# A change to a kernel

A Trainium2 kernel in Tile for eight cores. Each change is traced through the code before it is run; then its result is given, and at the end why.

## The inputs

From the reference program:

~~~python
kernel_name = 'mk_hybrid_d1_jaxref_r8_9f1d19'
~~~

The reference program's inputs, by name, type and shape, before any split over the cores:

~~~text
L0_attn_a_x: bfloat16 [4, 512, 256]
L0_attn_a_Wq: bfloat16 [256, 256]
L0_attn_a_bq: bfloat16 [256]
L0_attn_a_Wk: bfloat16 [256, 256]
L0_attn_a_bk: bfloat16 [256]
L0_attn_a_Wv: bfloat16 [256, 256]
L0_attn_a_bv: bfloat16 [256]
L0_attn_a_Wo: bfloat16 [256, 256]
L0_attn_a_bo: bfloat16 [256]
L0_attn_b_Wv: bfloat16 [256, 256]
L0_attn_b_Wg: bfloat16 [256, 256]
L0_attn_b_bg: bfloat16 [256]
L0_attn_b_Wq: bfloat16 [256, 256]
L0_attn_b_bq: bfloat16 [256]
L0_attn_b_Wo: bfloat16 [256, 256]
L0_ffn_W1: bfloat16 [1024, 256]
L0_ffn_W2: bfloat16 [256, 1024]
L0_ffn_W3: bfloat16 [1024, 256]
~~~

## The kernel

This version passes the check below.

~~~python
import numpy as np
import ml_dtypes
import concourse.bass as bass
import concourse.tile as tile
from concourse import mybir
BF = mybir.dt.bfloat16
F32 = mybir.dt.float32
ACT = mybir.ActivationFunctionType
OP = mybir.AluOpType
AX = mybir.AxisListType
GROUP = [list(range(8))]
EPS = 1e-5
DECAY = 0.95
def input_shard_spec():
    eight = ("core_a", "core_b", "hbm")
    return {
        "L0_attn_a_x": (("core_a", "core_b"), None, None),
        "L0_ffn_W1": (eight, None),
        "L0_ffn_W2": (eight, None),
        "L0_ffn_W3": (eight, None),
    }
def _consts():
    ident = np.eye(128, dtype=np.float32)
    had = np.ones((1, 1), dtype=np.float32)
    for _ in range(7):
        had = np.block([[had, had], [had, -had]])
    masks = np.zeros((128, 4), np.float32)
    for p in range(128):
        masks[p, (p % 64) // 16] = 1.0
    cb = np.concatenate([ident, masks, had], axis=1).astype(ml_dtypes.bfloat16)
    dyn = np.zeros((8, 128, 136), np.float32)
    a = DECAY ** 128
    for r in range(8):
        if r % 2 == 1:
            dyn[r, :, :128] = DECAY ** np.arange(1, 129)
        else:
            dyn[r, :, 128 + r] = a
            dyn[r, :, 128 + r + 1] = 1.0
    return cb, dyn.astype(ml_dtypes.bfloat16)
def kernel(tc, ins, outs):
    nc = tc.nc
    out = outs[0]
    cb_np, dyn_np = _consts()
    cb_d = nc.inline_tensor(cb_np, "cb_const")
    dyn_d = nc.inline_tensor(dyn_np, "dyn_const")
    g = lambda k: ins["L0_" + k]
    x = g("attn_a_x")
    from contextlib import ExitStack
    ET = mybir.EngineType
    with ExitStack() as st:
        st.enter_context(tc.manual_schedule(engines={ET.PE, ET.Activation, ET.DVE, ET.Pool}))
        W = st.enter_context(tc.tile_pool(name="w", bufs=1))
        D = st.enter_context(tc.tile_pool(name="d", bufs=2))
        PS = st.enter_context(tc.tile_pool(name="ps", bufs=2, space=bass.MemoryType.PSUM))
        PM = st.enter_context(tc.tile_pool(name="pm", bufs=1, space=bass.MemoryType.PSUM))
        def wt(name, shape, dt=BF):
            return W.tile(shape, dt, name=name)
        xall = wt("xall", [128, 4, 256])
        wn = {}
        for k in ("attn_a_Wk", "attn_a_Wq", "attn_a_Wv", "attn_a_Wo"):
            wn[k] = wt(k, [128, 2, 256])
        cb = wt("cb", [128, 260])
        w1s = wt("w1s", [128, 256])
        w3s = wt("w3s", [128, 256])
        w2s = wt("w2s", [32, 1024])
        bvb = wt("bvb", [128, 256])
        bob = wt("bob", [128, 256])
        xown = wt("xown", [128, 2, 256])
        dyn = wt("dyn", [128, 136])
        def ld(eng, t, src):
            eng.dma_start(out=t, in_=src)
        osplit = lambda k: g(k).rearrange("(o p) i -> p o i", p=128)
        row = lambda k: g(k).rearrange("(o c) -> o c", o=1).broadcast_to([128, 256])
        ld(nc.sync, xall[:, 0:2, :], x[0, 0:256, :].rearrange("(t p) c -> p t c", p=128))
        ld(nc.scalar, xall[:, 2:4, :], x[0, 256:512, :].rearrange("(t p) c -> p t c", p=128))
        ld(nc.sync, cb[:], cb_d[:, :])
        ld(nc.scalar, wn["attn_a_Wk"][:], osplit("attn_a_Wk"))
        ld(nc.sync, wn["attn_a_Wq"][:], osplit("attn_a_Wq"))
        ld(nc.sync, wn["attn_a_Wv"][:], osplit("attn_a_Wv"))
        bcol = {}
        with nc.allow_non_contiguous_dma(reason="bias columns"):
            for k in ("attn_a_bk", "attn_a_bq", "attn_b_bg", "attn_b_bq"):
                bcol[k] = wt(k, [128, 2])
                ld(nc.gpsimd if "attn_a" in k else nc.sync, bcol[k][:], g(k).rearrange("(m p) -> p m", p=128))
        ld(nc.sync, w1s[:], g("ffn_W1")[:, :])
        ld(nc.sync, w3s[:], g("ffn_W3")[:, :])
        ld(nc.sync, w2s[:], g("ffn_W2")[:, :])
        ld(nc.sync, bvb[:], row("attn_a_bv"))
        pid_sp = nc.sync.partition_id()
        xv = x[0].rearrange("(i h p) c -> h p i c", h=2, p=128)
        ld(nc.sync, xown[:], xv[bass.ds(pid_sp % 2, 1)].rearrange("o p i c -> (o p) i c"))
        ld(nc.sync, dyn[:], dyn_d[bass.ds(pid_sp, 1)].rearrange("o p k -> (o p) k"))
        ld(nc.sync, wn["attn_a_Wo"][:], osplit("attn_a_Wo"))
        ld(nc.sync, bob[:], row("attn_a_bo"))
        wb = {}
        for k in ("attn_b_Wg", "attn_b_Wv", "attn_b_Wq", "attn_b_Wo"):
            wb[k] = wt(k, [128, 2, 256])
            ld(nc.sync, wb[k][:], g(k).rearrange("(k p) m -> p k m", p=128))
        ident = cb[:, 0:128]
        masks = cb[:, 128:132]
        had = cb[:, 132:260]
        powt = dyn[:, 0:128]
        selb = dyn[:, 128:136]
        mhalf = wt("mhalf", [128, 4], F32)
        zt = wt("zt", [128, 512])
        nc.vector.memset(zt[:], 0.0)
        nc.vector.memset(mhalf[:], -0.5)
        junk = wt("junk", [128, 1], F32)
        nc.scalar.activation(junk[:], mhalf[:, 0:1], ACT.Exp)
        bst = [wt("bst%d" % i, [128, 4, 9], F32) for i in range(3)]
        for b in bst:
            nc.vector.memset(b[:, :, 6:8], 0.0)
            nc.vector.memset(b[:, :, 8:9], 256.0 * EPS)
        vaug = wt("vaug", [128, 4, 16, 17])
        nc.vector.memset(vaug[:, :, :, 16:17], 1.0)
        dec = wt("dec", [128, 128], F32)
        nc.vector.memset(dec[:], DECAY)
        prev = (nc.vector.partition_id() // 2) * 2
        def warm(p, n):
            for _ in range(n):
                nc.tensor.matmul(p, zt[:, 0:128], zt[:, 0:p.shape[-1]], start=True, stop=True)
        steps, rings, nwarm = {}, {"mm": 3, "s": 2, "o": 1}, [0]
        def op(name, eng, dur, deps, fn, alloc=(), mode=0):
            assert name not in steps, name
            steps[name] = (eng, dur, [d for d in deps if d is not None], fn, list(alloc), mode)
        def pre_warm(t):
            if nwarm[0]:
                warm(t[:].rearrange("p a b -> p (a b)")[:, 0:512] if len(t.shape) == 3 else t[:], nwarm[0])
                nwarm[0] = 0
        def mmt(dt=F32):
            t = PM.tile([128, 512], F32, name="mm", tag="mm", bufs=3)
            pre_warm(t)
            return t[:] if dt == F32 else t[:].bitcast(dt)
        def ot():
            t = PM.tile([128, 512], F32, name="o", tag="o", bufs=1)
            pre_warm(t)
            return t[:]
        def st2(dt=F32):
            t = PS.tile([128, 2, 512], F32, name="s", tag="s")
            pre_warm(t)
            return [t[:, k, :] if dt == F32 else t[:, k, :].bitcast(dt) for k in range(2)]
        def acc(c):
            return (mmt() if c == 0 else ot())[:, 0:256]
        def tmp(c, dt=F32, n=1):
            if c == 0:
                return [mmt(dt) for _ in range(n)]
            return st2(dt)[0:n]
        T = {}
        def cp(eng, o_, i_):
            (nc.scalar.copy if eng == "A" else nc.vector.tensor_copy)(o_, i_)
        wT = {}
        def w_tr(k, eng, deps, ring="mm"):
            wT[k] = wt(k + "T", [128, 2, 256])
            def a():
                T[k] = (mmt(BF) if ring == "mm" else st2(BF)[0])[:, 0:512].rearrange("p (i o) -> p i o", i=2)
                for o in range(2):
                    for i in range(2):
                        nc.tensor.transpose(T[k][:, i, o * 128:(o + 1) * 128], wn[k][:, o, i * 128:(i + 1) * 128], ident)
            op(k, "P", 0.27, deps, a, [(ring, k + "c")])
            op(k + "c", eng, 0.48 if eng == "A" else 0.33, [k], lambda: cp(eng, wT[k][:], T[k]))
            return k + "c"
        xnT = wt("xnT", [128, 2, 512])
        kT = wt("kT", [128, 2, 512])
        qm = wt("qm", [128, 2, 2, 4, 128])
        mv1 = [wt("mv1%d" % i, [128, 2], F32) for i in range(4)]
        rs1 = [wt("rs1%d" % i, [128, 1], F32) for i in range(4)]
        xn1 = wt("xn1", [128, 4, 256])
        def stats(t):
            def a():
                nc.vector.bn_stats(bst[0][:, t, 0:6], xall[:, t, :])
                nc.vector.bn_aggr(mv1[t][:], bst[0][:, t, :])
            op("sta%d" % t, "V", 0.54, ["x%d" % (t // 2)], a)
        def xnorm(t):
            op("rs%d" % t, "G", 0.5, ["sta%d" % t],
               lambda: nc.gpsimd.tensor_tensor(rs1[t][:], mv1[t][:, 1:2], mhalf[:, 0:1], OP.pow))
            op("xn%d" % t, "V", 0.26, ["rs%d" % t],
               lambda: nc.vector.tensor_scalar(xn1[:, t, :], xall[:, t, :], mv1[t][:, 0:1], rs1[t][:], OP.subtract, OP.mult))
        def xtr(hh, eng):
            n = "xt%d" % hh
            def a():
                T[n] = mmt(BF)[:, 0:512].rearrange("p (k t q) -> p k t q", k=2, t=2)
                for t in range(2):
                    for k in range(2):
                        nc.tensor.transpose(T[n][:, k, t, :], xn1[:, 2 * hh + t, k * 128:(k + 1) * 128], ident)
            op(n, "P", 0.27, ["xn%d" % (2 * hh), "xn%d" % (2 * hh + 1), "cb"], a, [("mm", n + "c")])
            op(n + "c", eng, 0.48 if eng == "A" else 0.33, [n],
               lambda: cp(eng, xnT[:, :, hh * 256:(hh + 1) * 256], T[n].rearrange("p k t q -> p k (t q)")))
        def kproj(hh, m, eng):
            n = "K%d%d" % (hh, m)
            def a():
                T[n] = mmt()[:, 0:256]
                for k in range(2):
                    nc.tensor.matmul(T[n], wT["attn_a_Wk"][:, k, m * 128:(m + 1) * 128], xnT[:, k, hh * 256:(hh + 1) * 256], start=(k == 0), stop=(k == 1))
            def b():
                o_, bk = kT[:, m, hh * 256:(hh + 1) * 256], bcol["attn_a_bk"][:, m:m + 1]
                if eng == "A":
                    nc.scalar.activation(o_, T[n], ACT.Identity, bias=bk)
                else:
                    nc.vector.tensor_scalar(o_, T[n], bk, None, OP.add)
            op(n, "P", 0.27, ["attn_a_Wkc", "xt%dc" % hh], a, [("mm", n + "c")])
            op(n + "c", eng, 0.37, [n], b)
        def qproj(hh, m):
            n = "Q%d%d" % (hh, m)
            def a():
                T[n] = mmt()[:, 0:128]
                for k in range(2):
                    rhs = xnT[:, k, hh * 256:(hh + 1) * 256].rearrange("p (h q) -> p h q", h=2)[:, bass.ds(par, 1)].rearrange("p o q -> p (o q)")
                    nc.tensor.matmul(T[n], wT["attn_a_Wq"][:, k, m * 128:(m + 1) * 128], rhs, start=(k == 0), stop=(k == 1))
            def b():
                nc.vector.scalar_tensor_tensor(qm[:, hh, m], T[n].unsqueeze(1).broadcast_to([128, 4, 128]), bcol["attn_a_bq"][:, m:m + 1],
                                               masks.unsqueeze(2).broadcast_to([128, 4, 128]), OP.add, OP.mult)
            op(n, "P", 0.14, ["attn_a_Wqc", "xt%dc" % hh], a, [("mm", n + "c")])
            op(n + "c", "V", 0.62, [n], b)
        def vproj(t):
            n = "V%d" % t
            def a():
                T[n] = mmt()[:, 0:256]
                for k in range(2):
                    nc.tensor.matmul(T[n], xnT[:, k, t * 128:(t + 1) * 128], wT["attn_a_Wv"][:, k, :], start=(k == 0), stop=(k == 1))
            def b():
                nc.vector.tensor_tensor(vaug[:, t, :, 0:16], T[n].rearrange("p (h d) -> p h d", h=16), bvb[:].rearrange("p (h d) -> p h d", h=16), OP.add)
            op(n, "P", 0.27, ["attn_a_Wvc", "xt%dc" % (t // 2)], a, [("mm", n + "c")])
            op(n + "c", "V", 0.34, [n], b)
        oo, S, P_ = {}, {}, {}
        U = [(i, m, 2 * kp + kk) for i in range(2) for kp in range(2) for m in range(2) for kk in range(2)]
        def att_alloc(i):
            def a():
                oo[i] = PM.tile([128, 512], F32, name="o", tag="o", bufs=1)[:, 0:272].rearrange("p (h d) -> p h d", h=16)
                nc.vector.memset(oo[i], 0.0)
            op("ms%d" % i, "V", 0.3, [], a, [("o", "on%d" % i)])
        def att_unit(n):
            i, m, kt = U[n]
            def sc():
                S[n] = PS.tile([128, 2, 512], F32, name="s", tag="s")
                for b in range(2):
                    nc.tensor.matmul(S[n][:, b, :], kT[64 * b:64 * b + 64, m, kt * 128:(kt + 1) * 128],
                                     qm[64 * b:64 * b + 64, i, m].rearrange("p e q -> p (e q)"), start=True, stop=True)
            def ex():
                P_[n] = D.tile([128, 2, 4, 128], BF, name="pt", tag="pt", bufs=6)
                nc.scalar.activation(P_[n][:].rearrange("p a e q -> p (a e q)"), S[n][:].rearrange("p a b -> p (a b)"), ACT.Exp, scale=0.25)
            def av():
                for b in range(2):
                    for e in range(4):
                        h = m * 8 + b * 4 + e
                        nc.tensor.matmul(oo[i][:, h, :], P_[n][:, b, e, :], vaug[:, kt, h, :],
                                         start=False, stop=True, skip_group_check=True)
            op("S%d" % n, "P", 0.27, ["K%d%dc" % (kt // 2, m), "Q%d%dc" % (i, m)], sc, [("s", "E%d" % n)], 1)
            op("E%d" % n, "A", 0.91, ["S%d" % n] + (["E%d" % (n - 1)] if n else []), ex)
            op("AV%d" % n, "P", 0.31, ["E%d" % n, "V%dc" % kt, "ms%d" % i], av)
        wsend = wt("wsend", [128, 4, 128])
        wall = wt("wall", [128, 8, 512])
        w2send = wt("w2send", [128, 256])
        w2h = wt("w2h", [128, 8, 256])
        def gather(dst, src):
            with tc.collective(replica_groups=GROUP, shared_outs=[dst[:]], sems=1) as cc:
                (recv,) = cc.sems
                inc = cc.remote_dma_broadcast_einops(dst[:], src, remote_sem=recv, repeat="R p f -> S p R f")
                cc.wait_inc(recv, inc, acquire=[dst[:]])
        fw = [wt("fw%d" % i, [128, 8, 32], BF if i == 3 else F32) for i in range(4)]
        def prep_w13():
            def a():
                T["w13"] = mmt(BF)[:, 0:512].rearrange("p (a b) -> p a b", a=4)
                for n, w in enumerate((w1s, w3s)):
                    for k in range(2):
                        nc.tensor.transpose(T["w13"][:, n * 2 + k, :], w[:, k * 128:(k + 1) * 128], ident)
            op("w13", "P", 0.27, ["w13d"], a, [("mm", "w13c")])
            op("w13c", "V", 0.33, ["w13"], lambda: nc.vector.tensor_copy(out=wsend[:], in_=T["w13"]))
            op("w13s", "G", 0.4, ["w13c"], lambda: gather(wall, wsend[:].rearrange("p a b -> p (a b)")))
            op("wall", "Z", 3.6, ["w13s"], lambda: None)
        def prep_w2():
            def a():
                T["w2"] = mmt(BF)[:, 0:256].rearrange("p (j d) -> p j d", j=8)
                for j in range(8):
                    nc.tensor.transpose(T["w2"][:, j, :], w2s[:, j * 128:(j + 1) * 128], ident[0:32, 0:32])
            op("w2", "P", 0.3, ["w13d"], a, [("mm", "w2c")])
            op("w2c", "V", 0.33, ["w2"], lambda: nc.vector.tensor_copy(out=fw[0][:], in_=T["w2"]))
            last = "w2c"
            for i, lvl in enumerate((1, 2, 4)):
                def f(i=i, lvl=lvl):
                    s4 = fw[i][:].rearrange("p a d -> p (a d)").rearrange("p (a two b) -> p a two b", two=2, b=lvl * 32)
                    d4 = fw[i + 1][:].rearrange("p a d -> p (a d)").rearrange("p (a two b) -> p a two b", two=2, b=lvl * 32)
                    nc.gpsimd.tensor_tensor(d4[:, :, 0], s4[:, :, 0], s4[:, :, 1], OP.add)
                    nc.gpsimd.tensor_tensor(d4[:, :, 1], s4[:, :, 0], s4[:, :, 1], OP.subtract)
                op("fw%d" % i, "G", 0.82, [last], f)
                last = "fw%d" % i
            def b():
                T["w2h"] = mmt()[:, 0:256]
                nc.tensor.matmul(T["w2h"], had, fw[3][:].rearrange("p j d -> p (j d)"), start=True, stop=True)
            op("w2h", "P", 0.14, [last], b, [("mm", "w2hc")])
            op("w2hc", "V", 0.33, ["w2h"], lambda: nc.vector.tensor_scalar(w2send[:], T["w2h"], 1.0 / 32.0, None, OP.mult))
            op("w2s", "G", 0.4, ["w2hc", "w13s"], lambda: gather(w2h, w2send[:]))
            op("w2all", "Z", 2.2, ["w2s", "wall"], lambda: None)
        def w13(n, k, j):
            return wall[:, j, (n * 2 + k) * 128:(n * 2 + k + 1) * 128]
        def w2j(j):
            return w2h[:, :, j * 32:(j + 1) * 32]
        lfrecv = [wt("lfr%d" % i, [128, 8, 2 + i], F32) for i in range(2)]
        bad = wt("bad", [128, 2, 16], F32)
        fsum = wt("fsum", [128, 1])
        flag = wt("flag", [1, 1], mybir.dt.int32)
        pre = wt("pre", [128, 2], F32)
        prt = wt("prt", [128, 2, 8], F32)
        hb = wt("hb", [128, 2, 2], F32)
        wos = wt("wos", [128, 2, 256])
        every = [wt("every%d" % i, [128, 8, 256]) for i in range(2)]
        def prep_b():
            nc.gpsimd.tensor_scalar(hb[:, 0], bcol["attn_b_bg"][:], 0.5, 0.0, OP.mult, OP.add)
            nc.gpsimd.tensor_scalar(hb[:, 1], bcol["attn_b_bq"][:], 0.5, 0.0, OP.mult, OP.add)
            nc.gpsimd.tensor_scalar(wos[:], wb["attn_b_Wo"][:], 0.25 * (1.0 - DECAY), 0.0, OP.mult, OP.add)
        def dt_(c, name, shape, dt=BF):
            return D.tile(shape, dt, name=name, tag=name + str(c))
        X = [{}, {}]
        def ln(c, n, src):
            x_, b, q = X[c], bst[1 + c], "%d%s" % (c, n)
            ev = "V" if q == "0a" else "A"
            def bn():
                nc.vector.bn_stats(b[:, 0, 0:6], x_["y"])
            def ba():
                x_["mv"] = dt_(c, "mv", [128, 2], F32)
                nc.vector.bn_aggr(x_["mv"][:], b[:, 0, :])
            def pw():
                x_["rs"] = dt_(c, "rs", [128, 1], F32)
                nc.gpsimd.tensor_tensor(x_["rs"][:], x_["mv"][:, 1:2], mhalf[:, 0:1], OP.pow)
            def xc():
                x_["xc"] = dt_(c, "xc", [128, 256])
                nc.vector.tensor_scalar(x_["xc"][:], x_["y"], x_["mv"][:, 0:1], None, OP.subtract)
            def xr():
                x_["xr"] = dt_(c, "xr", [128, 256])
                cp(ev, x_["xr"][:], x_["y"])
            def dg():
                x_["dg"] = dt_(c, "dg", [128, 128])
                nc.vector.tensor_scalar(x_["dg"][:], ident, x_["rs"][:], None, OP.mult)
            def tr():
                x_["p"] = tmp(c)[0][:, 0:256].rearrange("p (k q) -> p k q", k=2)
                for k in range(2):
                    nc.tensor.matmul(x_["p"][:, k, :], x_["xc"][:, k * 128:(k + 1) * 128], x_["dg"][:], start=True, stop=True)
            def xT():
                x_["xT"] = dt_(c, "xT", [128, 2, 128])
                cp(ev, x_["xT"][:], x_["p"])
            A1 = lambda e: [("mm" if c == 0 else "s", e)]
            op("bn" + q, "V", 0.33, [src], bn)
            op("ba" + q, "V", 0.08, ["bn" + q], ba)
            op("pw" + q, "G", 0.5, ["ba" + q], pw)
            op("xc" + q, "V", 0.39, ["ba" + q], xc)
            op("xr" + q, ev, 0.26 if ev == "A" else 0.33, ["xc" + q], xr)
            op("dg" + q, "V", 0.16, ["pw" + q], dg)
            op("tr" + q, "P", 0.15, ["dg" + q, "xc" + q], tr, A1("xT" + q))
            op("xT" + q, ev, 0.26 if ev == "A" else 0.33, ["tr" + q], xT)
            return "xT" + q, "xr" + q
        def wo(c, on_step, slot):
            x_ = X[c]
            def a():
                x_["y"] = acc(c)
                nc.tensor.matmul(x_["y"], ident, xown[:, c, :], start=True, stop=False)
                nc.tensor.matmul(x_["y"], ident, bob[:], start=False, stop=False)
            def b():
                x_["p"] = tmp(c, BF)[0][:, 0:256].rearrange("p (k q) -> p k q", k=2)
                for k in range(2):
                    nc.tensor.transpose(x_["p"][:, k, :], x_["on"][:, k * 128:(k + 1) * 128], ident)
            def d():
                x_["oT"] = dt_(c, "oT", [128, 2, 128])
                nc.vector.tensor_copy(out=x_["oT"][:], in_=x_["p"])
            def e():
                for k in range(2):
                    nc.tensor.matmul(x_["y"], x_["oT"][:, k, :], wT["attn_a_Wo"][:, k, :], start=False, stop=(k == 1))
            AY = [("mm" if c == 0 else "o", "xr%da" % c)]
            op("woa%d" % c, "P", 0.26, [slot, "xod"], a, AY)
            op("wob%d" % c, "P", 0.14, [on_step, "attn_a_Woc"], b, [("mm" if c == 0 else "s", "woc%d" % c)])
            op("woc%d" % c, "V", 0.2, ["wob%d" % c], d)
            op("wod%d" % c, "P", 0.26, ["woa%d" % c, "woc%d" % c], e)
            return "wod%d" % c
        def ffn(c, n, xT, xr, silu, nxt):
            x_, q = X[c], "%d%s" % (c, n)
            def al():
                x_["hid"] = dt_(c, "hid", [128, 8, 128])
            def mk(hf):
                def mm(w, half):
                    T_ = x_["G"][hf][w].rearrange("p (j q) -> p j q", j=4)
                    for j in (2 * half, 2 * half + 1):
                        for k in range(2):
                            nc.tensor.matmul(T_[:, j, :], w13(w, k, hf * 4 + j), x_["xT"][:, k, :], start=(k == 0), stop=(k == 1))
                def gm():
                    if hf == 0:
                        al()
                    x_["G"] = x_.get("G") or {}
                    x_["G"][hf] = [mmt(), None] if c == 0 else tmp(1, n=2)
                    mm(0, 0)
                def um():
                    if c == 0:
                        x_["G"][hf][1] = mmt()
                    mm(1, 0)
                def sg():
                    x_["sg%d" % hf] = dt_(c, "sg%d" % hf, [128, 512])
                    if silu:
                        nc.scalar.activation(x_["sg%d" % hf][:], x_["G"][hf][0], ACT.Silu)
                    else:
                        nc.scalar.activation(x_["sg%d" % hf][:], x_["G"][hf][0], ACT.Tanh, scale=0.5)
                def aa():
                    x_["aa%d" % hf] = dt_(c, "aa%d" % hf, [128, 512], F32)
                    nc.vector.scalar_tensor_tensor(x_["aa%d" % hf][:], x_["sg%d" % hf][:], 1.0, x_["G"][hf][0], OP.add, OP.mult)
                def hd(half):
                    js, cs = slice(hf * 4 + 2 * half, hf * 4 + 2 * half + 2), slice(256 * half, 256 * half + 256)
                    h_ = x_["hid"][:, js, :].rearrange("p j q -> p (j q)")
                    if silu:
                        nc.vector.tensor_tensor(h_, x_["G"][hf][1][:, cs], x_["sg%d" % hf][:, cs], OP.mult)
                    else:
                        nc.vector.scalar_tensor_tensor(h_, x_["aa%d" % hf][:, cs], 0.5, x_["G"][hf][1][:, cs], OP.mult, OP.mult)
                def ym(half):
                    if hf == 0 and half == 0:
                        x_["y"] = acc(c)
                        nc.tensor.matmul(x_["y"], ident, x_["xr"][:], start=True, stop=False)
                    for j in (4 * hf + 2 * half, 4 * hf + 2 * half + 1):
                        nc.tensor.matmul(x_["y"], x_["hid"][:, j, :], w2j(j), start=False, stop=(j == 7))
                h = "%d" % hf
                gate = "s" + h + q if silu else "a" + h + q
                if c == 0:
                    ga, ua = [("mm", gate)], [("mm", "hb" + h + q)]
                else:
                    ga, ua = [("s", "hb" + h + q)], []
                op("g" + h + q, "P", 0.28, [xT, "wall"] + ([] if hf == 0 else ["ub0" + q]), gm, ga)
                op("gb" + h + q, "P", 0.28, ["g" + h + q], lambda: mm(0, 1))
                op("u" + h + q, "P", 0.28, ["gb" + h + q], um, ua)
                op("ub" + h + q, "P", 0.28, ["u" + h + q], lambda: mm(1, 1))
                op("s" + h + q, "A", 0.48, ["gb" + h + q] + (["silu"] if silu else []), sg)
                if not silu:
                    op("a" + h + q, "V", 0.6, ["s" + h + q], aa)
                op("h" + h + q, "V", 0.34, ["ub" + h + q, gate], lambda: hd(0))
                op("hb" + h + q, "V", 0.34, ["h" + h + q], lambda: hd(1))
                op("y" + h + q, "P", 0.27 if hf else 0.4, ["h" + h + q, xr, "w2all"] + ([] if hf == 0 else ["yb0" + q]), lambda: ym(0),
                   [("mm" if c == 0 else "o", nxt)] if hf == 0 else [])
                op("yb" + h + q, "P", 0.27, ["hb" + h + q, "y" + h + q], lambda: ym(1))
            mk(0)
            mk(1)
            return "yb1" + q
        def attnb(c, xT, xr):
            x_, q = X[c], "%d" % c
            def proj(dst, k_):
                for m in range(2):
                    for k in range(2):
                        nc.tensor.matmul(dst[:, m * 128:(m + 1) * 128], wb[k_][:, k, m * 128:(m + 1) * 128], x_["xT"][:, k, :], start=(k == 0), stop=(k == 1))
            def gm():
                x_["bk"] = tmp(c, n=2)
                proj(x_["bk"][0], "attn_b_Wg")
            def vm():
                proj(x_["bk"][1], "attn_b_Wv")
            def qm_():
                x_["bq"] = tmp(c)[0]
                proj(x_["bq"], "attn_b_Wq")
            def tg(m):
                def f():
                    if m == 0:
                        x_["tg"] = dt_(c, "tg", [128, 256], F32)
                    sl = slice(m * 128, (m + 1) * 128)
                    nc.scalar.activation(x_["tg"][:, sl], x_["bk"][0][:, sl], ACT.Tanh, scale=0.5, bias=hb[:, 0, m:m + 1])
                return f
            def tq(m):
                def f():
                    if m == 0:
                        x_["tq"] = dt_(c, "tq", [128, 256], F32)
                    sl = slice(m * 128, (m + 1) * 128)
                    nc.scalar.activation(x_["tq"][:, sl], x_["bq"][:, sl], ACT.Tanh, scale=0.5, bias=hb[:, 1, m:m + 1])
                return f
            def sto(m):
                def f():
                    if m == 0:
                        x_["sto"] = dt_(c, "sto", [128, 256], F32)
                    sl = slice(m * 128, (m + 1) * 128)
                    nc.vector.scalar_tensor_tensor(x_["sto"][:, sl], x_["tg"][:, sl], 1.0, x_["bk"][1][:, sl], OP.add, OP.mult)
                return f
            def sc(m):
                def f():
                    if m == 0:
                        x_["mem"] = dt_(c, "mem", [128, 2 + c, 128], F32)
                    sl = slice(m * 128, (m + 1) * 128)
                    nc.vector.tensor_tensor_scan(x_["mem"][:, m, :], dec[:], x_["sto"][:, sl], 0.0 if c == 0 else pre[:, m:m + 1], OP.mult, OP.add)
                return f
            def bc():
                with tc.collective(replica_groups=GROUP, shared_outs=[lfrecv[c][:]], sems=1) as cc:
                    (recv,) = cc.sems
                    inc = cc.remote_dma_broadcast_einops(lfrecv[c][:], x_["mem"][:, :, 127], remote_sem=recv, repeat="R p f -> S p R f")
                    cc.wait_inc(recv, inc, acquire=[lfrecv[c][:]])
            v2 = lambda t: t[:].rearrange("p (m q) -> p m q", m=2)
            def pq():
                x_["pq"] = dt_(c, "pq", [128, 2, 128])
                nc.vector.scalar_tensor_tensor(x_["pq"][:], v2(x_["tq"]), 1.0, powt.unsqueeze(1).broadcast_to([128, 2, 128]), OP.add, OP.mult)
            def ld_():
                x_["ld"] = dt_(c, "ld", [128, 2, 128])
                nc.vector.scalar_tensor_tensor(x_["ld"][:], v2(x_["tq"]), 1.0, x_["mem"][:, 0:2], OP.add, OP.mult)
            def lc():
                x_["lc"] = dt_(c, "lc", [128, 2, 128])
                for m in range(2):
                    nc.vector.tensor_scalar(x_["lc"][:, m], x_["pq"][:, m], lfrecv[c][:, bass.ds(prev, 1), m], None, OP.mult)
            def pr():
                nc.vector.tensor_tensor(prt[:], lfrecv[0][:].rearrange("p r m -> p m r"),
                                        selb.unsqueeze(1).broadcast_to([128, 2, 8]), OP.mult)
                nc.vector.tensor_reduce(pre[:], prt[:], AX.X, OP.add)
            def za():
                x_["y"] = acc(c)
                nc.tensor.matmul(x_["y"], ident, x_["xr"][:], start=True, stop=False)
                for m in range(2):
                    nc.tensor.matmul(x_["y"], x_["ld"][:, m, :], wos[:, m, :], start=False, stop=False)
            def zb():
                for m in range(2):
                    nc.tensor.matmul(x_["y"], x_["lc"][:, m, :], wos[:, m, :], start=False, stop=(m == 1))
            R = "mm" if c == 0 else "s"
            op("bg" + q, "P", 0.27, [xT, "wbd"], gm, [("mm", "tg1" + q), ("mm", "st1" + q)] if c == 0 else [("s", "st1" + q)])
            op("bv" + q, "P", 0.27, ["bg" + q], vm)
            op("bq" + q, "P", 0.27, ["bv" + q], qm_, [(R, "tq1" + q)])
            for m in range(2):
                n = "%d%s" % (m, q)
                op("tg" + n, "A", 0.25, ["bg" + q, "prb"], tg(m))
                op("st" + n, "V", 0.2, ["tg" + n, "bv" + q], sto(m))
                op("sc" + n, "V", 0.32, ["st" + n] + (["pr"] if c else []), sc(m))
                op("tq" + n, "A", 0.25, ["bq" + q], tq(m))
            if c == 1:
                op("bad1", "V", 0.12, ["sc01", "ck0", "ck1"], lambda: nc.vector.tensor_reduce(x_["mem"][:, 2, 127:128], bad[:].rearrange("p a b -> p (a b)"), AX.X, OP.add))
            op("bc" + q, "G", 0.75, ["sc0" + q, "sc1" + q] + (["bad1"] if c else []), bc)
            op("pq" + q, "V", 0.33, ["tq0" + q, "tq1" + q], pq)
            op("ld" + q, "V", 0.33, ["tq0" + q, "tq1" + q, "sc0" + q, "sc1" + q], ld_)
            op("lc" + q, "V", 0.33, ["bc" + q, "pq" + q], lc)
            if c == 0:
                op("pr", "V", 0.3, ["bc0"], pr)
            op("za" + q, "P", 0.4, ["ld" + q, xr, "prb"], za, [("mm" if c == 0 else "o", "xr%dc" % c)])
            op("zb" + q, "P", 0.27, ["lc" + q, "za" + q], zb)
            return "zb" + q
        def finish(c, src):
            def f():
                X[c]["of"] = dt_(c, "of", [128, 256])
                nc.vector.tensor_copy(out=X[c]["of"][:], in_=X[c]["y"])
            def snd():
                with tc.collective(replica_groups=GROUP, shared_outs=[every[c][:]], sems=1) as cc:
                    (recv,) = cc.sems
                    inc = cc.remote_dma_broadcast_einops(every[c][:], X[c]["of"][:], remote_sem=recv, repeat="R p f -> S p R f")
                    cc.wait_inc(recv, inc, acquire=[every[c][:]])
                for h in range(2):
                    nc.sync.dma_start(out=out[:, :, :].rearrange("b (i h p) c -> i h p b c", i=2, h=2)[c, h],
                                      in_=every[c][:].rearrange("p (b h) c -> p h b c", h=2)[:, h])
            op("of%d" % c, "V", 0.33, [src], f)
            op("snd%d" % c, "G", 2.7 if c == 0 else 5.5, ["of%d" % c] + (["snd0"] if c else []), snd)
        def run(hop=0.2, own=0.08):
            import functools
            succ = {n: [] for n in steps}
            for n, v in steps.items():
                for p in v[2]:
                    succ[p].append(n)
            @functools.lru_cache(None)
            def tail(n):
                e, d = steps[n][0:2]
                return d + max([tail(m) + (hop if steps[m][0] != e else own) for m in succ[n]] or [0.0])
            engs = "PAVG"
            free = {"P": 4.6, "A": 2.95, "V": 2.1, "G": 1.75}
            live = {r: [] for r in rings}
            end, todo, last_mode, order = {}, set(steps), 0, []
            def settle():
                again = True
                while again:
                    again = False
                    for n in sorted(todo):
                        e, d, deps = steps[n][0:3]
                        if e == "Z" and all(p in end for p in deps):
                            end[n] = max([end[p] for p in deps] or [0.0]) + d
                            todo.discard(n)
                            again = True
            settle()
            while todo:
                best = None
                for e in engs:
                    cand = []
                    for n in todo:
                        if steps[n][0] != e or not all(p in end for p in steps[n][2]):
                            continue
                        r = max([end[p] + (hop if steps[p][0] != e else own if e == "V" else 0.02) for p in steps[n][2]] or [0.0])
                        ok, slot = True, 0.0
                        for ring in {a[0] for a in steps[n][4]}:
                            need = sum(a[0] == ring for a in steps[n][4])
                            lst = live[ring]
                            for q in lst[:max(0, len(lst) + need - rings[ring])]:
                                if q not in end:
                                    ok = False
                                else:
                                    slot = max(slot, end[q] + hop)
                        if not ok:
                            continue
                        t = max(r, slot, free[e])
                        if e == "P" and steps[n][5] != last_mode:
                            t += 0.1
                        cand.append((t, -tail(n), n, max(slot, free[e])))
                    if cand:
                        t = min(cand)[0]
                        near = min((c_ for c_ in cand if c_[0] <= t + 0.12), key=lambda c_: (c_[1], c_[0], c_[2]))
                        if best is None or near[0] < best[0]:
                            best = near
                t, _, n, avail = best
                e, d, deps, f, alloc, mode = steps[n]
                if e == "P":
                    last_mode = mode
                    gap = t - avail
                    nwarm[0] = min(4, int((gap - 0.1) / 0.28)) if alloc and mode == 0 and gap > 0.38 else 0
                free[e] = t + d
                end[n] = t + d
                todo.discard(n)
                for ring, q in alloc:
                    live[ring].append(q)
                    while len(live[ring]) > rings[ring]:
                        live[ring].pop(0)
                order.append((t, n))
                f()
                nwarm[0] = 0
                settle()
            return order
        def norm(c):
            def a():
                X[c]["r"] = dt_(c, "r", [128, 16], F32)
                nc.vector.reciprocal(X[c]["r"][:], oo[c][:, :, 16])
            def b():
                X[c]["on"] = dt_(c, "on", [128, 256])
                nc.vector.tensor_tensor(X[c]["on"][:].rearrange("p (h d) -> p h d", h=16), oo[c][:, :, 0:16],
                                        X[c]["r"][:].unsqueeze(2).broadcast_to([128, 16, 16]), OP.mult)
            def ck():
                X[c]["cl"] = dt_(c, "cl", [128, 16], F32)
                nc.gpsimd.tensor_scalar(X[c]["cl"][:], X[c]["r"][:], 1e-20, 1e20, OP.max, OP.min)
            op("cl%d" % c, "G", 0.2, ["re%d" % c], ck)
            op("ck%d" % c, "V", 0.1, ["cl%d" % c],
               lambda: nc.vector.tensor_tensor(bad[:, c], X[c]["cl"][:], X[c]["r"][:], OP.not_equal))
            op("re%d" % c, "V", 0.17, ["AV%d" % (8 * c + k) for k in range(8)], a)
            op("on%d" % c, "V", 0.34, ["re%d" % c], b)
        def arrive(name, t):
            op(name, "Z", t, [], lambda: None)
        for name, t in (("x0", 2.3), ("x1", 2.8), ("cb", 3.2), ("wkd", 3.6), ("wqd", 4.0), ("bkd", 3.6), ("wvd", 4.5),
                        ("w13d", 6.2), ("bvd", 6.4), ("xod", 8.6), ("wod", 8.8), ("wbd", 11.0)):
            arrive(name, t)
        par = nc.tensor.partition_id() % 2
        warm(mmt(), 7)
        for t in range(4):
            stats(t)
            xnorm(t)
        w_tr("attn_a_Wk", "A", ["wkd", "cb"], "s")
        w_tr("attn_a_Wq", "A", ["wqd", "cb"], "s")
        w_tr("attn_a_Wv", "V", ["wvd", "cb"])
        w_tr("attn_a_Wo", "V", ["wod", "cb"])
        xtr(0, "V")
        xtr(1, "V")
        for hh in range(2):
            for m in range(2):
                kproj(hh, m, "A" if hh == 0 and m == 0 else "V")
                qproj(hh, m)
        for t in range(4):
            vproj(t)
        prep_w13()
        prep_w2()
        att_alloc(0)
        att_alloc(1)
        steps["ms1"][2].append("on0")
        for n in range(16):
            att_unit(n)
        op("prb", "G", 0.9, ["wbd"], prep_b)
        op("silu", "A", 1.4, ["E15"], lambda: nc.scalar.activation(junk[:], P_[15][:, 1, 3, 127:128], ACT.Silu))
        def chains(norm):
            for c in range(2):
                norm(c)
                y = wo(c, "on%d" % c, None if c == 0 else "on1")
                xT, xr = ln(c, "a", y)
                y = ffn(c, "a", xT, xr, c == 1, "xr%db" % c)
                xT, xr = ln(c, "b", y)
                y = attnb(c, xT, xr)
                xT, xr = ln(c, "c", y)
                y = ffn(c, "c", xT, xr, True, "of%d" % c)
                finish(c, y)
        def flags():
            def b():
                T["fl"] = mmt()[0:1, 0:1]
                nc.tensor.matmul(T["fl"], fsum[:], vaug[:, 0, 0, 16:17], start=True, stop=True)
            def r():
                with nc.allow_low_precision("a count"):
                    nc.vector.tensor_reduce(fsum[:], lfrecv[1][:, :, 2], AX.X, OP.add)
            op("fl", "V", 0.12, ["bc1", "of1"], r)
            op("flm", "P", 0.1, ["fl"], b, [("mm", "flc")])
            op("flc", "V", 0.12, ["flm"], lambda: nc.vector.tensor_copy(out=flag[:], in_=T["fl"]))
        chains(norm)
        flags()
        run()
        def safe(c):
            def a():
                mx = dt_(c, "mx", [128, 16], F32)
                rr = dt_(c, "rr", [128, 16], F32)
                on = dt_(c, "on", [128, 256])
                X[c]["on"] = on
                for h in range(16):
                    m, b, e = h // 8, (h // 4) % 2, h % 4
                    ss = st2()[0]
                    nc.tensor.matmul(ss, qm[64 * b:64 * b + 64, c, m, e, :], kT[64 * b:64 * b + 64, m, :], start=True, stop=True)
                    nc.vector.tensor_reduce(mx[:, h:h + 1], ss, AX.X, OP.max)
                    nc.vector.tensor_scalar(mx[:, h:h + 1], mx[:, h:h + 1], -0.25, None, OP.mult)
                    p = D.tile([128, 512], BF, name="sp", tag="sp", bufs=2)
                    nc.scalar.activation(p[:], ss, ACT.Exp, scale=0.25, bias=mx[:, h:h + 1])
                    pT = mmt(BF)[:, 0:512].rearrange("p (k q) -> p k q", k=4)
                    for k in range(4):
                        nc.tensor.transpose(pT[:, k, :], p[:, k * 128:(k + 1) * 128], ident)
                    ps = D.tile([128, 4, 128], BF, name="sps", tag="sps", bufs=2)
                    nc.vector.tensor_copy(out=ps[:], in_=pT)
                    o_ = ot()[:, 0:17]
                    for k in range(4):
                        nc.tensor.matmul(o_, ps[:, k, :], vaug[:, k, h, :], start=(k == 0), stop=(k == 3))
                    nc.vector.reciprocal(rr[:, h:h + 1], o_[:, 16:17])
                    nc.vector.tensor_scalar(on[:, h * 16:h * 16 + 16], o_[:, 0:16], rr[:, h:h + 1], None, OP.mult)
            op("on%d" % c, "V", 20.0, ["on0"] if c else [], a)
        again = nc.values_load(flag[0:1, 0:1], min_val=0, max_val=1 << 20)
        with tc.If(again > 0):
            steps.clear()
            for n in ("xod", "wbd", "wall", "w2all", "prb", "silu", "attn_a_Woc", "ck0", "ck1"):
                op(n, "Z", 0.0, [], lambda: None)
            chains(safe)
            run()
~~~

## The check

Each version is built for the chip and then run in the instruction-level simulator with its race detector on. The run must end, and the outputs must be finite and agree with the reference within bounds. A version can fail by a data race, a semaphore race, a deadlock, NaN or inf, wrong values, a read of memory that it has not written, or a refusal by the build. The simulator fills memory that was never written with NaN and refuses most reads of bytes that still belong to an earlier tile. Tile gives a tile its slot at its first write; tiles of one tag take their slots in the order in which the code first writes them, while other ready work may be reordered; a deadlock over slots is found when the kernel is built.

## Change 1, to the kernel above

~~~diff
--- before.py
+++ after.py
@@ -237,7 +237,7 @@
                                      qm[64 * b:64 * b + 64, i, m].rearrange("p e q -> p (e q)"), start=True, stop=True)
             def ex():
                 P_[n] = D.tile([128, 2, 4, 128], BF, name="pt", tag="pt", bufs=6)
-                nc.scalar.activation(P_[n][:].rearrange("p a e q -> p (a e q)"), S[n][:].rearrange("p a b -> p (a b)"), ACT.Exp, scale=0.25)
+                nc.scalar.activation(P_[n][:].rearrange("p a e q -> p (a e q)"), S[n][:].rearrange("p a b -> p (a b)"), ACT.Exp, scale=25.0)
             def av():
                 for b in range(2):
                     for e in range(4):
~~~

### Trace

1. The diff has one hunk, in `ex()`: the Exp activation's immediate goes from `scale=0.25` to `scale=25.0`. It reads PSUM tile `S[n]` (tag "s", [128, 2, 512]) and writes `P_[n]` (tag "pt", 6 buffers, bf16). No shape, tag, bank, index, semaphore or step duration changes.

2. Legality. An ACTIVATE computes func(scale * in + bias) with an immediate scale (the Trainium skill's ScalarE page), so 25.0 is as encodable as 0.25. Build, slot order and waits stay the same, since `run()` schedules from durations and dependencies that did not move. No race, deadlock or refusal comes from the edit itself.

3. Arithmetic on the first path. A head has 16 channels, so the reference factor is 1/sqrt(16) = 0.25, as `safe` also uses. The fast path now takes exp(25 s), a softmax 100 times sharper. For every unit n = 0, 7, 15 the contents of `P_[n]` are wrong as softmax weights. Question: do these values reach the compared output?

4. `finish` writes `out` from `every[c]`, so the first pass does write wrong values. The code continues, however: `again = nc.values_load(flag[0:1, 0:1], ...)` and `with tc.If(again > 0):`, in which `chains(safe)` recomputes everything from `on` onward and writes `out` again. The outcome turns on whether `flag` is positive.

5. Flag chain. `r` is the reciprocal of `oo[c][:, :, 16]`, the sum of weights against the ones column. `cl` clamps r to [1e-20, 1e20], and `bad[:, c]` is `cl != r`. A denominator above 1e20 needs 25 s above about 46, so s above about 1.84. A denominator below 1e-20 needs all 512 keys near s < -2.1, which is unlikely. One row anywhere suffices: `bad1` sums `bad`, `bc1` broadcasts it, and `fl` sums over the 8 cores.

6. Size of s. The weights' scale is in lines not printed. With q and k of spread near 0.3, s has spread about 0.4; 512 x 512 x 16 samples per batch reach several spreads, above 2. With unit q and k the spread is 4 and the threshold is passed in almost every row. Only quite small weights leave the flag at zero, and then the values stay wrong.

7. Count bounds. Per partition and core at most 32, over 8 cores 256, which bf16 holds exactly. `flm` sums 128 partitions: at most 32768, below `max_val=1 << 20`. All cores receive the same counts, so all take the same branch and the collectives in it match.

8. Overflow. If 25 s exceeds about 88 (s > 3.5), Exp gives inf, the denominator is inf, r = 0, and `on` gets inf * 0 = NaN, which runs through chains a to c. Does that spoil the flag? r = 0 clamps to 1e-20, so `bad` is 1 and finite; `lfrecv[1][:, :, 2]` carries only the count, and `flm` uses `fsum` and the ones column. The flag survives. A check that stops on inf on the way would stop here, with large weights.

9. Second pass. `safe` reads `qm`, `kT` and `vaug`, none derived from `P_`. It subtracts the row maximum (`mx` times -0.25 as bias) with `scale=0.25`, so exponents are at most 0. `on` is a fresh tile; `woa` starts with `start=True`, which overwrites PSUM, so old NaN is not added in. `mem`, `lfrecv`, `pre`, `prt` and `every` are all rewritten before their reads. `bad` is kept and is only summed again.

10. Branch dependencies. Placeholders for "xod", "wall", "w2all", "prb", "ck0", "ck1" and others stand for finished work. `on1` depends on `on0`; `wod` needs `wT["attn_a_Wo"]`, already made. The branch is built in the passing version too, so slots there resolve equally; its execution is what may be newly exercised, and Tile supplies the waits.

11. Weighing. The riskiest new value is the Exp output in `P_[n]`. The lines that recover are `OP.not_equal` on `cl` and `with tc.If(again > 0)`. The forecast leans to a pass through the safe branch, with inf on the way (large weights) and uncorrected wrong values (very small weights) as the rivals.

Verdict before the run: it passes the check (chance of passing: 52 in 100).

### Result

The version produced NaN or inf.

~~~text
concourse.bass_interp.WorkerFailure: Worker process crashed during simulation: 1 (exit code 1), 2 (exit code 1), 3 (exit code 1), 4 (exit code 1), 5 (exit code 1), 6 (exit code 1), 7 (exit code 1), 8 (exit code 1)
Worker 1 raised bass_rust.NonfiniteError: dt.float32@s_274_set:[[1024, 128], [1, 1024]]_acted has 29778 nonfinite elements, 22.71881103515625%
(The other workers' errors are in this exception's `raised`, and on stderr.)
~~~

## Why change 1 failed

Another version passed the same check. Against the failing version (the hunks that bear on the fault; 4 others are left out):

~~~diff
--- before.py
+++ after.py
@@ -237,7 +238,7 @@
                                      qm[64 * b:64 * b + 64, i, m].rearrange("p e q -> p (e q)"), start=True, stop=True)
             def ex():
                 P_[n] = D.tile([128, 2, 4, 128], BF, name="pt", tag="pt", bufs=6)
-                nc.scalar.activation(P_[n][:].rearrange("p a e q -> p (a e q)"), S[n][:].rearrange("p a b -> p (a b)"), ACT.Exp, scale=25.0)
+                nc.scalar.activation(P_[n][:].rearrange("p a e q -> p (a e q)"), S[n][:].rearrange("p a b -> p (a b)"), ACT.Exp, scale=0.25)
             def av():
                 for b in range(2):
                     for e in range(4):
~~~

The message names a float32 result of [128, 1024], tagged `_acted`. The only activation of that width reads `S[n]`, `[128, 2, 512]` flattened, in `ex()`, and `s_274` in the message carries that tile's name, `name="s"`, so it is the Exp with `scale=25.0`, the one line that the change touched. Which unit n it was is not printed.

ScalarE computes func(scale * in + bias) with fp32 internals (the Trainium skill's ScalarE page). fp32 exp overflows above about 88.7, so any score s above 88.7 / 25 = 3.55 gives inf. In this tile 29778 of 131072 elements, 22.7 percent, did. For roughly normal scores that puts 3.55 at about 0.75 spreads, a spread near 4.7. With `scale=0.25` the limit is s near 355, far out of reach.

The simulator stops at the activation, so the flag and `tc.If(again > 0)` never run. The deciding rule, that inf on the way fails, comes from the check and the message. The hunk that restores `scale=0.25` removes the overflow and cures it.

On a chip only the checker objects: by the code an inf denominator gives `r` = 0, `OP.not_equal` marks it in `bad`, and the `safe` chain recomputes `out` with its own 0.25 and row maximum (not run).

The trace in hindsight. Step 8 had the mechanism, inf once s exceeds about 3.5, but tied it to "large weights", and step 11 ranked the safe branch above it. Step 6 had already taken unit q and k, spread 4, as a case that sets the flag. In that same case 3.55 is less than one spread, so about a fifth of the scores overflow.

The two limits were never put side by side. The flag needs s above 46.05 / 25 = 1.84 and overflow needs 3.55, so a pass required the largest score to fall between them. A core computes 16 x 256 x 512 = 2,097,152 scores per pass. At about five spreads, a spread of 0.71 already overflows, and one below about 0.37 leaves the values wrong.

Step 8 also left open whether inf on the way fails, although the check lists "NaN or inf" among the failures without limiting it to the outputs. The reasoning in steps 5, 7 and 9 about recovery agrees with the code, but it concerns lines this run never reached.

To carry over. When the scale of an Exp without a row maximum is raised, divide 88.7 by the new scale and compare it with the likely largest score. A later fallback branch does not help where the check fails on inf along the way.
